# A change to a kernel

A Trainium2 kernel in raw Bass. Each change is traced through the code before it is run; then its result is given, and at the end why.

## The inputs

From the reference program:

~~~python
kernel_name = 'mk_adj_preln_d2_adj_256_c91f43'
~~~

The reference program's inputs, by name, type and shape:

~~~text
x: float32 [16, 1024, 256]
adj: int32 [16, 1024, 1024]
L0_gnn_a_0: float32 [256, 1]
L0_gnn_a_1: float32 [256, 1]
L0_gnn_a_2: float32 [256, 1]
L0_gnn_a_3: float32 [256, 1]
L1_gnn_W: float32 [4, 256, 64]
L1_gnn_a_src: float32 [4, 5, 64]
L1_gnn_a_dst: float32 [4, 5, 64]
L1_gnn_bias: float32 [4, 64]
L1_gnn_ln_gamma: float32 [4, 64]
L1_gnn_ln_beta: float32 [4, 64]
~~~

## The kernel

This version passes the check below. Parts that the changes do not touch are left out, as marked.

~~~python
from contextlib import ExitStack
from itertools import count
import concourse.bass as bass
from concourse import mybir
ALU = mybir.AluOpType
ACT = mybir.ActivationFunctionType
F32 = mybir.dt.float32
F32R = mybir.dt.float32r
BF16 = mybir.dt.bfloat16
I32 = mybir.dt.int32
U8 = mybir.dt.uint8
U32 = mybir.dt.uint32
AX_X = mybir.AxisListType.X
P = 128
B, N, D = 16, 1024, 256
R = N // P
C = D // P
K0 = 4
H, E, T1 = 4, 64, 5
HT = H * T1
WN = D + 2 * HT
WF = D + 2 * H
LN_EPS = 1e-5
HEAD_EPS = 1e-6
SLOPE0, SLOPE1 = 0.2, 0.01
NEG0, NEG1 = -9000000000000000.0, -1000000000.0
BIG = 2.0 ** 90
SPREAD = 40.0
CAP = 44.0
UNITS = R * H
Q_RING = 4
ADJ_RING = 2
TINY = 2.0 ** -100
LIMIT = 2.0 ** 80
HI_LO = ("hi", "lo")
PRODUCTS = ((0, 0), (1, 0), (0, 1))
UNIT_PLAN = [(0, 0)] * 4 + [(0, 8), (4, 4), (4, 4), (4, 0)]
END_PLAN = (2, 2)
class Steps:
    def __init__(self, eng, sem, start=0):
        self.eng, self.sem, self.start, self.n = eng, sem, start, 0
    def did(self, ins):
        ins.then_inc(self.sem, 1)
        self.n += 1
    def settle(self):
        self.eng.wait_ge(self.sem, self.start + self.n)
def constants(nc, ctx, ins):
    sb = lambda name, shape, dt: ctx.enter_context(nc.sbuf_tensor(name, shape, dt))
    sem = lambda name: ctx.enter_context(nc.semaphore(name))
# ... lines 50 to 63 left out
    with ExitStack() as own:
        tb = lambda name, shape, dt: own.enter_context(nc.sbuf_tensor(name, shape, dt))
        pb = lambda name, shape: own.enter_context(nc.psum_tensor(name, shape, F32))
        sm = lambda name: own.enter_context(nc.semaphore(name))
# ... lines 68 to 81 left out
        def _(sp):
            for h in range(H):
                sp.dma_start(wa[:, :, h * E:(h + 1) * E],
                             ins["L1_gnn_W"][h].rearrange("(c p) e -> p c e", p=P)).then_inc(w_in, 16)
            for k_, name in enumerate(["L0_gnn_a_0", "L0_gnn_a_1", "L0_gnn_a_2", "L0_gnn_a_3"]):
                sp.dma_start(aT[:, :, k_:k_ + 1],
                             ins[name].rearrange("(c p) o -> p c o", p=P),
                             allow_slow_non_contiguous=True).then_inc(w_in, 16)
            sp.wait_ge(w_in, 16 * (H + K0))
        @block.scalar
        def _(act):
            for i, name in enumerate(["L1_gnn_a_src", "L1_gnn_a_dst"]):
                act.dma_start(attn_rows[i * HT:(i + 1) * HT, :],
                              ins[name].rearrange("h t e -> (h t) e")).then_inc(attn_in, 16)
            for i, name in enumerate(["L1_gnn_bias", "L1_gnn_ln_gamma", "L1_gnn_ln_beta"]):
                act.dma_start(rows[:, i, :], ins[name].rearrange("(o h) e -> o (h e)", o=1)).then_inc(rows_in, 16)
            act.wait_ge(rows_in, 48)
# ... lines 99 to 157 left out
def general_path(nc, k, ins, out, flag):
    x, adj = ins["x"], ins["adj"]
    ident, aT, wa, bgb, eps = (k[n] for n in ("ident", "aT", "wa", "bgb", "eps"))
    with ExitStack() as ctx:
        sb = lambda name, shape, dt: ctx.enter_context(nc.sbuf_tensor("g_" + name, shape, dt))
        pb = lambda name, shape: ctx.enter_context(nc.psum_tensor("g_" + name, shape, F32))
        sem = lambda name: ctx.enter_context(nc.semaphore("g_" + name))
# ... lines 165 to 175 left out
        S = sb("S", [P, N], F32)
# ... lines 177 to 212 left out
        def stand(signal, value):
            nc.vector.wait_ge(signal, value)
            nc.vector.memset(idle[:], 0.0)
        def guarded(eng, body):
            if flag is None:
                body()
            else:
                need = eng.value_load(flag, min_val=0, max_val=1)
                with eng.If(need > 0):
                    body()
        @block.sync
        def _(sp):
            def body():
                with sp.Fori(0, B) as b:
                    sp.wait_ge(out_stored, b * (16 * R) + 1)
                    sp.dma_start(xs[:], x[b, :, :].rearrange("(r p) d -> p r d", p=P)).then_inc(x_in, 16)
                    for layer in range(2):
                        with sp.Fori(0, R) as t:
                            sp.wait_ge(masked, b * (2 * R) + layer * R + t + 1)
                            sp.dma_start(adj_t[:], adj[b, bass.ts(t, P), :]).then_inc(adj_in, 16)
                            if layer:
                                sp.wait_ge(out_ready, b * R + t + 1)
                                sp.dma_start(out[b, bass.ts(t, P), :], ot[:]).then_inc(out_stored, 16)
                sp.wait_ge(out_stored, 16 * R * B + 1)
            guarded(sp, body)
        @block.gpsimd
        def _(pool):
            def body():
                pool.memset(sel[:], 0.0).then_inc(sel_zero, 1)
                pool.wait_ge(sel_zero, 1)
                pool.affine_select(out=sel[:], in_=sel[:], compare_op=ALU.not_equal, fill=1.0, base=-HT,
                                   pattern=[[-1, HT], [0, P]], channel_multiplier=1).then_inc(sel_ready, 1)
            guarded(pool, body)
        @block.tensor
        def _(pe):
            def transpose_h(n):
                pe.wait_ge(h_ready, n)
                for r in range(R):
                    for c in range(C):
                        last = pe.transpose(ps_e[:, 2 * c + r // 4, (r % 4) * P:(r % 4 + 1) * P],
                                            hs[:, r, c * P:(c + 1) * P], ident[:])
                last.then_inc(hT_psum, 1)
            def transpose_p():
                for j in range(R):
                    last = pe.transpose(ps_t[:, j // 4, (j % 4) * P:(j % 4 + 1) * P],
                                        probs[:, j * P:(j + 1) * P], ident[:])
                return last
# ... lines 260 to 320 left out
            def norm(n):
                act.wait_ge(stats_ready, n)
                act.activation(sd[:], mv[:, :, 1], ACT.Sqrt, bias=eps[:, 0:1]).then_inc(sd_ready, 1)
                act.wait_ge(norm_ready, n)
                for r in range(R):
                    last = act.activation(hs[:, r, :], xs[:, r, :], ACT.Relu,
                                          bias=shift[:, r:r + 1], scale=rstd[:, r:r + 1])
                last.then_inc(h_ready, 1)
# ... lines 329 to 490 left out
def need(eng, signal, value):
    if not isinstance(value, int) or value > 0:
        eng.wait_ge(signal, value)
def plain_path(nc, k, ins, out, flag):
# ... lines 495 to 497 left out
    with ExitStack() as ctx:
        sb = lambda name, shape, dt=F32: ctx.enter_context(nc.sbuf_tensor("f_" + name, shape, dt))
        pb = lambda name, shape, dt=F32: ctx.enter_context(nc.psum_tensor("f_" + name, shape, dt))
# ... lines 501 to 550 left out
        S = {n: ctx.enter_context(nc.semaphore("f_" + n)) for n in (
            "ptlo_ready hlo_ready hlo2_ready hhi_ready "
            "x_in adj0_in adj1_in out_stored "
            "e_ready mt_psum pt_psum o_ready hT_psum h1T_psum pj_ready ut_psum ub_psum unit_done head_psum "
            "pos_ready mt_ready p_ready pt_ready h0_ready h1_ready hT_ready h1T_ready hw_ready ex_ready ut_ready ub_ready nT_ready "
            "t_ready x1_ready x1_step ln1_step st0_ready st1_ready sh0_ready sh1_ready ahT_ready ends_ready arg_ready parts_ready "
            "q_ready head_step head_done y_ready hvar_ready yn_ready tail_step arg_step ln_step worst_ready good_step "
# ... lines 558 to 560 left out
        def passes(eng, one_pass):
            one_pass(0, 0, True, False, False, True)
            one_pass(1, 1, True, True, False, True)
            last = B - 2 if B % 2 == 0 else B - 1
            if last > 2:
                with eng.Fori(2, last, 2) as g:
                    one_pass(g, 0, True, True, True, True)
                    one_pass(g + 1, 1, True, True, True, True)
            for g in range(max(last, 2), B + 2):
                one_pass(g, g % 2, g < B, g <= B, True, g + 1 < B)
        @block.sync
        def _(sp):
            def load_x(g, p):
                need(sp, S["xb_ready"], g - 1)
                need(sp, S["h1_ready"], g - 1)
                sp.dma_start(xs[p][:], x[g, :, :].rearrange("(r p) d -> p r d", p=P)).then_inc(S["x_in"], 16)
            def one_pass(g, p, do0, do1, do2, more):
                for r in range(R):
                    n = g * R + r
                    if do0:
                        need(sp, S["off_ready"], n - ADJ_RING + 1)
                        sp.dma_start(adj_t[r % ADJ_RING][:], adj[g, r * P:(r + 1) * P, :]).then_inc(S[f"adj{r % ADJ_RING}_in"], 16)
                    if r == 6 and more:
                        load_x(g + 1, 1 - p)
                    if r == 6 and do2:
                        need(sp, S["out_ready"], g - 1)
                        sp.dma_start(out[g - 2, :, :].rearrange("(r p) d -> p r d", p=P), y[:]).then_inc(S["out_stored"], 16)
# ... lines 588 to 591 left out
        def _(pe):
            def turn_h(g, p, c):
                if c == 0:
                    need(pe, S["h0_ready"], g + 1)
                    need(pe, S["t_ready"], g * R)
                else:
                    need(pe, S["ahT_ready"], g * 2 * C + 2)
                for r in range(R):
                    last = pe.transpose(e_ps[:, r // 4, (r % 4) * P:(r % 4 + 1) * P], hf[:, r, c * P:(c + 1) * P], ident[:])
                last.then_inc(S["hT_psum"], 1)
            def turn_mask(g, r, turned_u):
                n = g * R + r
                need(pe, S["off_ready"], n + 1)
                need(pe, S["mt_ready"], n)
                need(pe, S["ut_ready"], turned_u)
                for j in range(R):
                    last = pe.transpose(m_ps[:, j * P:(j + 1) * P], off[r % ADJ_RING][:, j * P:(j + 1) * P], identb[:])
                last.then_inc(S["mt_psum"], 1)
# ... lines 610 to 627 left out
            def turn_p(m, r, heads, spread_):
                need(pe, S["p_ready"], m + 1)
                need(pe, S["ptlo_ready"], m)
                need(pe, S["head_done"], heads)
                need(pe, S["ub_ready"], spread_)
                for j in range(R):
                    last = pe.transpose(t_ps[:, j // 4, (j % 4) * P:(j % 4 + 1) * P], ps[r % 2][:, j * P:(j + 1) * P], ident[:])
                last.then_inc(S["pt_psum"], 1)
# ... lines 636 to 642 left out
                        need(pe, S["hlo_ready"], g + 1)
                        need(pe, S["hlo2_ready"], g + 1)
                    for j in range(R):
                        last = pe.matmul(o_ps[:, 0:D], pT[a][:, j, :], hs[b][:, j, :],
                                         start=(i == 0 and j == 0), stop=(i == 2 and j == R - 1))
                last.then_inc(S["o_ready"], 1)
            def turn_h1(g, c):
                if c == 0:
                    need(pe, S["h1_ready"], g + 1)
                    need(pe, S["nT_ready"], g * H)
                else:
                    need(pe, S["h1T_ready"], g * C + 1)
                for r in range(R):
                    last = pe.transpose(n_ps[:, r // 4, (r % 4) * P:(r % 4 + 1) * P], h1[:, r, c * P:(c + 1) * P], ident[:])
                last.then_inc(S["h1T_psum"], 1)
            def project(g):
                need(pe, S["h1T_ready"], g * C + C)
                for r in range(R):
                    if r >= 2:
                        need(pe, S["hw_ready"], g * R + r - 1)
                    for c in range(C):
                        last = pe.matmul(n_ps[:, r % 2, 0:WF], h1T[:, c, r * P:(r + 1) * P], wf[:, c, :],
                                         start=(c == 0), stop=(c == C - 1))
                    last.then_inc(S["pj_ready"], 1)
            def turn_u(g, n):
                need(pe, S["mt_ready"], n)
                need(pe, S["parts_ready"], g + 1)
                for r in range(R):
                    last = pe.transpose(m_ps[0:3 * H, r * P:(r + 1) * P], parts[:, r, :, :].rearrange("p k h -> p (k h)"), identb[:])
                last.then_inc(S["ut_psum"], 1)
            def spread_u(g, m, h):
                if h == 0:
                    need(pe, S["ut_ready"], g + 1)
                    need(pe, S["hw_ready"], g * R + R)
                if h == 1:
                    need(pe, S["ptlo_ready"], m)
                if h == 2:
                    need(pe, S["t_ready"], min(m + 1, B * R) if isinstance(m, int) else m + 1)
                if h == 3:
                    need(pe, S["ub_ready"], g * H + 2)
                for half_ in range(2):
                    last = pe.matmul(spread_in[h][:, half_, :], pick[:, h, :], uT[:, half_ * 512:(half_ + 1) * 512],
                                     start=True, stop=True)
                last.then_inc(S["ub_psum"], 1)
            def unit(g, u):
                h, j = u // R, u % R
                need(pe, S["q_ready"], g * UNITS + u + 1)
                if u == 0:
                    need(pe, S["hb_ready"], g + 1)
                    need(pe, S["ub_ready"], g * H + 1)
                if j == 0:
                    need(pe, S["nT_ready"], g * H + h)
                for half_ in range(2):
                    last = pe.matmul(n_ps[0:E + 1, half_, :], hb[:, j, h, :], qs[u % Q_RING][:, half_ * 512:(half_ + 1) * 512],
                                     start=(j == 0), stop=(j == R - 1))
                last.then_inc(S["unit_done"], 1)
            def turn_head(g, h, m):
                need(pe, S["nT_ready"], g * H + h + 1)
                need(pe, S["ptlo_ready"], m)
                for i in range(R):
                    last = pe.transpose(num()[:, i // 4, i % 4, :], nT[:, i * P:(i + 1) * P], ident[0:E + 1, 0:E + 1])
                last.then_inc(S["head_psum"], 1)
            def one_pass(g, p, do0, do1, do2, more):
                todo = list(range(UNITS)) if do1 else []
                def units(count_):
                    for _ in range(count_ if todo else 0):
                        unit(g - 1, todo.pop(0))
                for r in range(R):
                    n = g * R + r
                    m = n if do0 or (do1 and r == 0) else B * R
                    before = (do0 and r > 0) or (do1 and r == 0)
                    heads = (g - 1) * H - 1 if r == 0 else (g - 1) * H + max(r - 5, 0)
                    if do0 and r != 4:
                        turn_mask(g, r, g if r > 4 else g - 1)
                    if before:
                        turn_p(n - 1, r - 1 if r else R - 1, heads, (g - 1) * H if r < 5 else g * H)
                    if do1 and r == 4:
                        turn_u(g - 1, n if do0 else B * R)
                    if do0:
                        scores(g, p, r)
                    if do0 and r == 4:
                        turn_mask(g, r, g)
                    if do1 and r == 4:
                        spread_u(g - 1, m, 0)
                        spread_u(g - 1, m, 1)
                    if r == 0 and do2:
                        turn_head(g - 2, H - 1, m)
                    if do1:
                        if r == 2:
                            turn_h1(g - 1, 0)
                        if r == 3:
                            project(g - 1)
                        if r >= 5:
                            turn_head(g - 1, r - 5, m)
                    units(UNIT_PLAN[r][0])
                    if before:
                        sum0(n - 1, g if r else g - 1)
                    if do1 and r == 2:
                        turn_h1(g - 1, 1)
                    if do1 and r == 4:
                        spread_u(g - 1, m, 2)
                        spread_u(g - 1, m, 3)
                    units(UNIT_PLAN[r][1])
                for c in range(C):
                    if more:
                        turn_h(g + 1, 1 - p, c)
                    units(END_PLAN[c])
                assert not todo
            turn_h(0, 0, 0)
            turn_h(0, 0, 1)
            passes(pe, one_pass)
        @block.scalar
        def _(act):
            def norm(g, xt, ht, shift_sig, done, rstd, shift, out_free, free_value, rows):
                if 0 in rows:
                    need(act, shift_sig, g + 1)
                    need(act, out_free, free_value)
                for r in rows:
                    last = act.activation(ht[:, r, :], xt[:, r, :], ACT.Relu, bias=shift[:, r:r + 1], scale=rstd[:, r:r + 1])
                if R - 1 in rows:
                    last.then_inc(done, 1)
            def norm0(g, p, rows):
                if 0 in rows:
                    need(act, S["hlo_ready"], g)
                    need(act, S["hlo2_ready"], g)
                norm(g, xs[p], hf, S["sh0_ready"], S["h0_ready"], rstd0, shift0, S["hT_psum"], g * C, rows)
            def split_h(g):
                need(act, S["o_ready"], g * R)
                act.activation(hs[0][:].rearrange("p r d -> p (r d)"), hf[:].rearrange("p r d -> p (r d)"), ACT.Copy)\
                    .then_inc(S["hhi_ready"], 1)
            def norm1(g, p, rows):
                if 0 in rows:
                    need(act, S["q_ready"], g * UNITS)
                norm(g, xs[p], h1, S["sh1_ready"], S["h1_ready"], rstd1, shift1, S["h1T_psum"], g * C, rows)
            def copy_hT(g, c):
                need(act, S["hT_psum"], g * C + c + 1)
                for half_ in range(2):
                    cols = slice(half_ * 512, (half_ + 1) * 512)
                    act.activation(hT[0][:, c, cols], e_ps[:, half_, :], ACT.Copy)
                    act.activation(ahT[0][:, c, cols], e_ps[:, half_, :], ACT.Copy, scale=aT[:, c, 0:1]).then_inc(S["hT_ready"], 1)
            def positive(n):
                need(act, S["e_ready"], n + 1)
                need(act, S["t_ready"], n)
                act.activation(pos[:], flat(e_ps[:]), ACT.Relu, scale=4.0).then_inc(S["pos_ready"], 1)
            def copy_pT(m):
                need(act, S["pt_psum"], m + 1)
                need(act, S["o_ready"], m)
                act.activation(pT[0][:].rearrange("p j i -> p (j i)"), flat(t_ps[:]), ACT.Copy).then_inc(S["pt_ready"], 1)
            def copy_mT(g, p, r):
                need(act, S["mt_psum"], g * R + r + 1)
                if r == 0:
                    need(act, S["q_ready"], (g - 1) * UNITS)
                act.activation(mT[p][:, :, r * P:(r + 1) * P], m_ps[:].rearrange("p (j i) -> p j i", j=R), ACT.Identity,
                               bias=one[:], scale=1.0 / BIG).then_inc(S["mt_ready"], 1)
            def exponent(n, r):
                need(act, S["t_ready"], n + 1)
                need(act, S["x1_ready"], n - 1)
                act.activation(ps[r % 2][:], ps[r % 2][:], ACT.Exp, bias=nm[:, r:r + 1], scale=-1.0,
                               accum_out=rs[r % 2][:]).then_inc(S["p_ready"], 1)
            def copy_h1T(g, c):
                need(act, S["h1T_psum"], g * C + c + 1)
                act.activation(h1T[:, c, :], flat(n_ps[:]), ACT.Copy).then_inc(S["h1T_ready"], 1)
            def copy_hw(g, rows):
                if 0 in rows:
                    need(act, S["y_ready"], g)
                    need(act, S["hbias_ready"], g)
                for r in rows:
                    need(act, S["pj_ready"], g * R + r + 1)
                    act.activation(hw[:, r, :], n_ps[:, r % 2, 0:WF], ACT.Copy).then_inc(S["hw_ready"], 1)
            def factors(g):
                need(act, S["arg_ready"], g + 1)
                need(act, S["unit_done"], g * UNITS)
                act.activation(U[:], argc[:], ACT.Exp).then_inc(S["ex_ready"], 1)
                act.activation(hb[:, :, :, E], argb[:], ACT.Exp).then_inc(S["ex_ready"], 1)
                act.activation(V[:], argb[:], ACT.Exp, scale=-(1.0 - SLOPE1)).then_inc(S["ex_ready"], 1)
            def copy_uT(g):
                need(act, S["ut_psum"], g + 1)
                act.activation(uT[:], m_ps[0:3 * H, :], ACT.Copy).then_inc(S["ut_ready"], 1)
            def copy_u(g, h):
                if h == 0:
                    need(act, S["q_ready"], g * UNITS)
                need(act, S["ub_psum"], g * H + h + 1)
                act.activation(ub[h], flat(spread_in[h][:]), ACT.Copy).then_inc(S["ub_ready"], 1)
            def copy_head(g, h):
                need(act, S["unit_done"], g * UNITS + (h + 1) * R)
                need(act, S["head_psum"], g * H + h)
                act.activation(nT[:], flat(n_ps[0:E + 1]), ACT.Copy).then_inc(S["nT_ready"], 1)
            def one_pass(g, p, do0, do1, do2, more):
                for r in range(R):
                    n = g * R + r
                    if do0 and r == 1:
                        split_h(g)
                    if (do0 and r > 0) or (do1 and r == 0):
                        copy_pT(n - 1)
                    if more and r == 6:
                        norm0(g + 1, 1 - p, range(0, 5))
                    if do1 and r == 4:
                        copy_uT(g - 1)
                    if do0 and r != 4:
                        copy_mT(g, p, r)
                    if do1 and r == 1:
                        norm1(g - 1, 1 - p, range(0, 2))
                    if do0:
                        positive(n)
                    if do0 and r == 4:
                        copy_mT(g, p, r)
                    if do1 and r == 1:
                        norm1(g - 1, 1 - p, range(2, 4))
                    if more and r == 6:
                        norm0(g + 1, 1 - p, range(5, R))
                    if do1 and r == 2:
                        copy_h1T(g - 1, 0)
                    if do1 and r == 3:
                        copy_hw(g - 1, range(2))
                    if do1 and r == 4:
                        for h in range(H):
                            copy_u(g - 1, h)
                    if do0:
                        exponent(n, r)
                    if do1 and r == 1:
                        norm1(g - 1, 1 - p, range(4, R))
                    if do1 and r == 2:
                        copy_h1T(g - 1, 1)
                    if do1 and r == 3:
                        copy_hw(g - 1, range(2, R))
                        factors(g - 1)
                    if do1 and 4 <= r < 7:
                        copy_head(g - 1, r - 4)
                if more:
                    copy_hT(g + 1, 0)
                    copy_hT(g + 1, 1)
                if do1:
                    copy_head(g - 1, H - 1)
            norm0(0, 0, range(R))
            copy_hT(0, 0)
            copy_hT(0, 1)
            passes(act, one_pass)
        @block.vector
        def _(dve):
            def stand(signal, value):
                if isinstance(value, int):
                    need(dve, signal, value)
                else:
                    dve.wait_ge(signal, value)
                    dve.memset(idle[:, bass.ts(next(turns) % 16, 1)], 0.0)
            def aggregate(mvx, stx, st_sig, step, value):
                stand(step, value)
                for r in range(R):
                    last = dve.bn_aggr(mvx[:, r, :], stx[:, r, :])
                last.then_inc(st_sig, 1)
            def shifted(g, mvx, rstd, shift, rstd_sig, sh_sig):
                need(dve, rstd_sig, g + 1)
                dve.scalar_tensor_tensor(shift[:], mvx[:, :, 0], -1.0, rstd[:], ALU.mult, ALU.mult).then_inc(sh_sig, 1)
            def stats0_(g, p):
                need(dve, S["x_in"], g * 16 + 16)
                need(dve, S["h0_ready"], g)
                for r in range(R):
                    last = dve.bn_stats(stats0[:, r, :], xs[p][:, r, :])
                last.then_inc(S["ln_step"], 1)
                aggregate(mv0, stats0, S["st0_ready"], S["ln_step"], g + 1)
            def scale_hT(g, c):
                for half_ in range(2):
                    cols = slice(half_ * 512, (half_ + 1) * 512)
                    need(dve, S["hT_ready"], (g * C + c) * 2 + half_ + 1)
                    dve.tensor_tensor(hT[1][:, c, cols], e_ps[:, half_, :], hT[0][:, c, cols], ALU.subtract)
                    dve.scalar_tensor_tensor(ahT[1][:, c, cols], e_ps[:, half_, :], aT[:, c, 0:1], ahT[0][:, c, cols],
                                             ALU.mult, ALU.subtract).then_inc(S["ahT_ready"], 1)
            def rest_of_p(m):
                need(dve, S["pt_ready"], m + 1)
                dve.tensor_tensor(pT[1][:].rearrange("p j i -> p (j i)"), flat(t_ps[:]),
                                  pT[0][:].rearrange("p j i -> p (j i)"), ALU.subtract).then_inc(S["ptlo_ready"], 1)
            def rest_of_h(g):
                need(dve, S["hhi_ready"], g + 1)
                dve.tensor_tensor(hs[1][:, 0:4, :], hf[:, 0:4, :], hs[0][:, 0:4, :], ALU.subtract).then_inc(S["hlo_ready"], 1)
            def leaky(n, r):
                need(dve, S["pt_psum"], n - 1)
                stand(S["pos_ready"], n + 1)
                dve.tensor_tensor_reduce(ps[r % 2][:], flat(e_ps[:]), pos[:], -SLOPE0, 3.0e38, ALU.add, ALU.min,
                                         nm[:, r:r + 1]).then_inc(S["t_ready"], 1)
            def add0(m, p, r):
                need(dve, S["p_ready"], m + 1)
                dve.reciprocal(rinv[:], rs[r % 2][:]).then_inc(S["x1_step"], 1)
                need(dve, S["o_ready"], m + 1)
                need(dve, S["x1_step"], m + 1)
                dve.scalar_tensor_tensor(xs[p][:, r, :], o_ps[:, 0:D], rinv[:], xs[p][:, r, :], ALU.mult, ALU.add)\
                    .then_inc(S["x1_ready"], 1)
                need(dve, S["x1_ready"], m + 1)
                dve.bn_stats(stats1[:, r, :], xs[p][:, r, :]).then_inc(S["ln1_step"], 1)
            def arguments(g):
                need(dve, S["hw_ready"], g * R + R)
                d = hw[:, :, D + H:WF]
                dve.tensor_reduce(ends[:, 0:H], d.rearrange("p r h -> p h r"), AX_X, ALU.max)
                dve.tensor_reduce(ends[:, H:2 * H], d.rearrange("p r h -> p h r"), AX_X, ALU.min, negate=True).then_inc(S["ends_ready"], 1)
                need(dve, S["all_ready"], g + 1)
                top = all_ends[:, 0:H].unsqueeze(1).broadcast_to([P, R, H])
                dve.tensor_tensor(spread[:, bass.ds(g, 1), :].rearrange("p o h -> p (o h)"), all_ends[:, 0:H], all_ends[:, H:2 * H], ALU.add)\
                    .then_inc(S["good_step"], 1)
                dve.tensor_tensor(argd[:], d, top, ALU.subtract)
                dve.tensor_tensor(argu[:], hw[:, :, D:D + H], top, ALU.add).then_inc(S["arg_step"], 1)
                need(dve, S["arg_step"], g * 5 + 1)
                dve.tensor_scalar(argb[:], argd[:], -CAP, None, ALU.max)
                dve.tensor_scalar(argc[:], argu[:], 1.0 - SLOPE1, CAP, ALU.mult, ALU.min).then_inc(S["arg_ready"], 1)
            def split_u(g):
                need(dve, S["ex_ready"], g * 3 + 3)
                dve.tensor_copy(parts[:, :, 0, :], U[:]).then_inc(S["arg_step"], 1)
                need(dve, S["arg_step"], g * 5 + 2)
                dve.tensor_tensor(rest[:, 0], U[:], parts[:, :, 0, :], ALU.subtract).then_inc(S["arg_step"], 1)
                need(dve, S["arg_step"], g * 5 + 3)
                dve.tensor_copy(parts[:, :, 1, :], rest[:, 0]).then_inc(S["arg_step"], 1)
                need(dve, S["arg_step"], g * 5 + 4)
                dve.tensor_tensor(rest[:, 1], rest[:, 0], parts[:, :, 1, :], ALU.subtract).then_inc(S["arg_step"], 1)
                need(dve, S["arg_step"], g * 5 + 5)
                dve.tensor_copy(parts[:, :, 2, :], rest[:, 1]).then_inc(S["parts_ready"], 1)
            def weigh(g, p, u):
                h, j = u // R, u % R
                if j == 0:
                    need(dve, S["ub_ready"], g * H + h + 1)
                if u == 0:
                    need(dve, S["mt_ready"], g * R + R)
                need(dve, S["unit_done"], g * UNITS + u - Q_RING + 1)
                dve.scalar_tensor_tensor(qs[u % Q_RING][:], ub[h], V[:, j, h:h + 1], mT[p][:, j, :], ALU.max, ALU.mult)\
                    .then_inc(S["q_ready"], 1)
            def head(g, h):
                need(dve, S["head_psum"], g * H + h + 1)
                dve.tensor_scalar(nsum[:].rearrange("p (a r) -> p a r", a=2), num()[:, :, :, E], TINY, None, ALU.max)\
                    .then_inc(S["head_step"], 1)
                need(dve, S["head_step"], (g * H + h) * 2 + 1)
                dve.reciprocal(ninv[:], nsum[:]).then_inc(S["head_step"], 1)
                if h == 0:
                    need(dve, S["out_stored"], g * 16)
                need(dve, S["head_step"], (g * H + h) * 2 + 2)
                dve.tensor_tensor(y[:, :, h * E:(h + 1) * E].rearrange("p (a r) e -> p a r e", a=2), num()[:, :, :, 0:E],
                                  ninv[:].rearrange("p (a r) -> p a r", a=2).unsqueeze(3).broadcast_to([P, 2, 4, E]), ALU.mult)\
                    .then_inc(S["head_done"], 1)
            def add1(g):
                need(dve, S["head_done"], g * H + H)
                dve.scalar_tensor_tensor(y[:], y[:], 0.0, hw[:, :, 0:D], ALU.max, ALU.add).then_inc(S["y_ready"], 1)
            def tail_stats(g, rows):
                if 0 in rows:
                    need(dve, S["y_ready"], g + 1)
                for i in range(rows[0] * H, (rows[-1] + 1) * H):
                    last = dve.bn_stats(hst[:, i, :], y[:, i // H, (i % H) * E:(i % H + 1) * E])
                if R - 1 in rows:
                    last.then_inc(S["tail_step"], 1)
            def tail_variance(g):
                need(dve, S["tail_step"], g * 4 + 1)
                dve.tensor_tensor(hsum[:], hst[:, :, 1], hst[:, :, 4], ALU.add)
                dve.tensor_tensor(hdif[:], hst[:, :, 1], hst[:, :, 4], ALU.subtract)
                dve.tensor_tensor(hm2[:], hst[:, :, 2], hst[:, :, 5], ALU.add).then_inc(S["tail_step"], 1)
                need(dve, S["tail_step"], g * 4 + 2)
                dve.scalar_tensor_tensor(hsq[:], hdif[:], 0.25, hdif[:], ALU.mult, ALU.mult).then_inc(S["tail_step"], 1)
                need(dve, S["tail_step"], g * 4 + 3)
                dve.scalar_tensor_tensor(hvar[:], hm2[:], 1.0 / E, hsq[:], ALU.mult, ALU.add).then_inc(S["hvar_ready"], 1)
            wide = lambda a: a[:].unsqueeze(2).broadcast_to([P, R * H, E])
            ye = y[:].rearrange("p r (h e) -> p (r h) e", h=H)
            def tail_centre(g):
                dve.scalar_tensor_tensor(ye, wide(hsum), -0.5, ye, ALU.mult, ALU.add).then_inc(S["tail_step"], 1)
            def tail_norm(g):
                need(dve, S["hrstd_ready"], g + 1)
                need(dve, S["tail_step"], g * 4 + 4)
                dve.tensor_tensor(ye, ye, wide(hrstd), ALU.mult).then_inc(S["yn_ready"], 1)
            def one_pass(g, p, do0, do1, do2, more):
                todo = list(range(UNITS)) if do1 else []
                def units(count_):
                    for _ in range(count_ if todo else 0):
                        weigh(g - 1, 1 - p, todo.pop(0))
                for r in range(R):
                    n = g * R + r
                    if (do0 and r > 2) or (do1 and r == 0):
                        rest_of_p(n - 1)
                    units(UNIT_PLAN[r][0])
                    if do0:
                        leaky(n, r)
                    if do1 and r >= 5:
                        head(g - 1, r - 5)
                    if do2 and r == 0:
                        head(g - 2, H - 1)
                    ahead = min(UNIT_PLAN[r][1], Q_RING) if r < R - 1 else len(todo)
                    units(ahead)
                    if do1 and r == 3:
                        arguments(g - 1)
                        split_u(g - 1)
                    if (do0 and r > 0) or (do1 and r == 0):
                        add0(n - 1, p if r else 1 - p, r - 1 if r else R - 1)
                    if do1 and r == 0:
                        need(dve, S["h1_ready"], g - 1)
                        aggregate(mv1, stats1, S["st1_ready"], S["ln1_step"], g * R)
                    if do0 and r == 0:
                        rest_of_h(g)
                        rest_of_p(n)
                    if do2 and r == 0:
                        add1(g - 2)
                    if do1 and r == 0:
                        shifted(g - 1, mv1, rstd1, shift1, S["rstd1_ready"], S["sh1_ready"])
                    if do2 and r == 0:
                        tail_stats(g - 2, range(0, 2))
                    if do2 and r == 1:
                        tail_stats(g - 2, range(2, 4))
                    if do0 and r == 1:
                        rest_of_p(n)
                    if do2 and r == 1:
                        tail_stats(g - 2, range(4, R))
                        tail_variance(g - 2)
                    if do2 and r == 2:
                        tail_centre(g - 2)
                    if do2 and r == 2:
                        tail_norm(g - 2)
                    if r == 5 and more:
                        stats0_(g + 1, 1 - p)
                    units(UNIT_PLAN[r][1] - ahead if r < R - 1 else 0)
                    if r == 5 and more:
                        shifted(g + 1, mv0, rstd0, shift0, S["rstd0_ready"], S["sh0_ready"])
                if do0:
                    stand(S["t_ready"], g * R + R)
                    dve.tensor_reduce(worst[:, bass.ds(g, 1)], nm[:], AX_X, ALU.max, apply_absolute_value=True)\
                        .then_inc(S["worst_ready"], 1)
                for c in range(C):
                    if more:
                        scale_hT(g + 1, c)
            stats0_(0, 0)
            shifted(0, mv0, rstd0, shift0, S["rstd0_ready"], S["sh0_ready"])
            scale_hT(0, 0)
            scale_hT(0, 1)
            passes(dve, one_pass)
            dve.wait_ge(S["worst_ready"], B)
            dve.wait_ge(S["good_step"], B)
            dve.tensor_scalar(good[:, 0:B], worst[:], LIMIT, None, ALU.is_lt)
            dve.tensor_scalar(good[:, B:], spread[:].rearrange("p g h -> p (g h)"), SPREAD, None, ALU.is_le).then_inc(S["good_step"], 1)
            dve.wait_ge(S["good_step"], B + 1)
            dve.tensor_reduce(bad[:, 0:1], good[:], AX_X, ALU.min).then_inc(S["good_step"], 1)
            dve.wait_ge(S["good_step"], B + 2)
            dve.tensor_scalar(bad[:, 0:1], bad[:, 0:1], -1.0, 1.0, ALU.mult, ALU.add).then_inc(S["good_step"], 1)
            dve.wait_ge(S["bad_ready"], 1)
            dve.tensor_copy(flag, bad[0:1, 1:2])
        @block.gpsimd
        def _(pool):
            def stand(signal, value):
                if isinstance(value, int):
                    need(pool, signal, value)
                else:
                    pool.wait_ge(signal, value)
                    pool.tensor_tensor(idle_p[:, bass.ts(next(turns) % 16, 1)], one[:], one[:], ALU.add)
            def inverse_root(g, var, eps_col, signal, ve, ve_ready, out_, ready, n):
                need(pool, signal, g + 1)
                pool.tensor_tensor(ve[:], var, eps[:, eps_col:eps_col + 1].broadcast_to([P, n]), ALU.add).then_inc(ve_ready, 1)
                need(pool, ve_ready, g + 1)
                pool.tensor_tensor(out_[:], ve[:], half[:, 0:n], ALU.pow).then_inc(ready, 1)
            def root0(g):
                inverse_root(g, mv0[:, :, 1], 0, S["st0_ready"], var0, S["var0_ready"], rstd0, S["rstd0_ready"], R)
            def missing(n, g, r):
                need(pool, S["e_ready"], n - ADJ_RING + 1)
                need(pool, S["mt_psum"], n - ADJ_RING + 1)
                stand(S[f"adj{r % ADJ_RING}_in"], g * (16 * R // ADJ_RING) + (r // ADJ_RING + 1) * 16)
                pool.tensor_scalar(off[r % ADJ_RING][:], adj_t[r % ADJ_RING][:].bitcast(U32), BIG, -BIG, ALU.mult, ALU.add)\
                    .then_inc(S["off_ready"], 1)
            by_head = lambda a: a.rearrange("p r (h e) -> p r h e", h=H)
            over_rows = lambda i: bgb[:, i, :].unsqueeze(1).broadcast_to([P, R, D])
            def ends_all(g):
                stand(S["ends_ready"], g + 1)
                pool.partition_all_reduce(all_ends[:], ends[:], P, bass.bass_isa.ReduceOp.max).then_inc(S["all_ready"], 1)
            def add_bias(g):
                need(pool, S["unit_done"], g * UNITS)
                need(pool, S["hw_ready"], g * R + R)
                pool.tensor_tensor(hb[:, :, :, 0:E], by_head(hw[:, :, 0:D]), by_head(over_rows(0)), ALU.add).then_inc(S["hbias_ready"], 1)
            def weigh_h(g):
                need(pool, S["ex_ready"], g * 3 + 2)
                need(pool, S["hbias_ready"], g + 1)
                pool.tensor_tensor(hb[:, :, :, 0:E], hb[:, :, :, 0:E], hb[:, :, :, E:E + 1].broadcast_to([P, R, H, E]), ALU.mult)\
                    .then_inc(S["hb_ready"], 1)
            def residual(g, p):
                need(pool, S["out_ready"], g)
                need(pool, S["x1_ready"], g * R + R)
                pool.tensor_tensor(xb[:], xs[p][:], over_rows(2), ALU.add).then_inc(S["xb_ready"], 1)
            def tail_gamma(g):
                need(pool, S["yn_ready"], g + 1)
                pool.tensor_tensor(y[:], y[:], over_rows(1), ALU.mult).then_inc(S["yg_ready"], 1)
            def tail_add(g):
                need(pool, S["yg_ready"], g + 1)
                need(pool, S["xb_ready"], g + 1)
                pool.tensor_tensor(y[:], y[:], xb[:], ALU.add).then_inc(S["out_ready"], 1)
            def one_pass(g, p, do0, do1, do2, more):
                for r in range(R):
                    n = g * R + r
                    if do0 and (r + 1 < R or more):
                        missing(n + 1, g if r + 1 < R else g + 1, (r + 1) % R)
                    if do1 and r == 0:
                        inverse_root(g - 1, mv1[:, :, 1], 0, S["st1_ready"], var1, S["var1_ready"], rstd1, S["rstd1_ready"], R)
                    if do0 and r == 0:
                        need(pool, S["hhi_ready"], g + 1)
                        pool.tensor_tensor(hs[1][:, 4:R, :], hf[:, 4:R, :], hs[0][:, 4:R, :], ALU.subtract).then_inc(S["hlo2_ready"], 1)
                    if do2 and r == 2:
                        inverse_root(g - 2, hvar[:], 1, S["hvar_ready"], hve, S["hve_ready"], hrstd, S["hrstd_ready"], R * H)
                    if do2 and r == 3:
                        tail_gamma(g - 2)
                        tail_add(g - 2)
                    if do1 and r == 3:
                        ends_all(g - 1)
                        add_bias(g - 1)
                        weigh_h(g - 1)
                    if do1 and r == 5:
                        residual(g - 1, 1 - p)
                    if more and r == 5:
                        root0(g + 1)
            root0(0)
            missing(0, 0, 0)
            passes(pool, one_pass)
            pool.wait_ge(S["good_step"], B + 3)
            pool.partition_all_reduce(bad[:, 1:2], bad[:, 0:1], P, bass.bass_isa.ReduceOp.max).then_inc(S["bad_ready"], 1)
def program(nc, ins, out):
    with ExitStack() as ctx:
        k = constants(nc, ctx, ins)
        flag = ctx.enter_context(nc.sbuf_tensor("flag", [1, 1], I32))[:]
        plain_path(nc, k, ins, out, flag)
        general_path(nc, k, ins, out, flag)
_INS = ["x", "adj", "L0_gnn_a_0", "L0_gnn_a_1", "L0_gnn_a_2", "L0_gnn_a_3", "L1_gnn_W", "L1_gnn_a_src",
        "L1_gnn_a_dst", "L1_gnn_bias", "L1_gnn_ln_gamma", "L1_gnn_ln_beta"]
def kernel(**inputs):
    import numpy as _np
    import concourse.bacc as _bacc
    from concourse import mybir as _mybir
    from concourse.bass_utils import run_bass_kernel_spmd as _run
    nc = _bacc.Bacc("TRN2", target_bir_lowering=False, num_devices=1)
    arrays, aps = {}, {}
    for name in _INS:
        a = _np.ascontiguousarray(inputs[name])
        arrays[f"in_{name}"] = a
        aps[name] = nc.dram_tensor(f"in_{name}", a.shape, _mybir.dt.from_np(a.dtype), kind="ExternalInput").ap()
    out = nc.dram_tensor("out_0", (B, N, D), F32, kind="ExternalOutput").ap()
    program(nc, aps, out)
    r = _run(nc, [arrays], core_ids=[0])
    return r.results[0]["out_0"]
~~~

## The check

Each version is built for the chip and then run in the instruction-level simulator with its race detector on. The run must end, and the outputs must be finite and agree with the reference within bounds. A version can fail by a data race, a semaphore race, a deadlock, NaN or inf, wrong values, a read of memory that it has not written, or a refusal by the build. The simulator fills memory that was never written with NaN and refuses most reads of bytes that still belong to an earlier tile.

## Change 1, to the kernel above

~~~diff
--- before.py
+++ after.py
@@ -840,14 +840,12 @@
                         copy_uT(g - 1)
                     if do0 and r != 4:
                         copy_mT(g, p, r)
-                    if do1 and r == 1:
-                        norm1(g - 1, 1 - p, range(0, 2))
                     if do0:
                         positive(n)
                     if do0 and r == 4:
                         copy_mT(g, p, r)
                     if do1 and r == 1:
-                        norm1(g - 1, 1 - p, range(2, 4))
+                        norm1(g - 1, 1 - p, range(0, 2))
                     if more and r == 6:
                         norm0(g + 1, 1 - p, range(5, R))
                     if do1 and r == 2:
@@ -860,7 +858,7 @@
                     if do0:
                         exponent(n, r)
                     if do1 and r == 1:
-                        norm1(g - 1, 1 - p, range(4, R))
+                        norm1(g - 1, 1 - p, range(2, R))
                     if do1 and r == 2:
                         copy_h1T(g - 1, 1)
                     if do1 and r == 3:
@@ -1017,6 +1015,12 @@
                         head(g - 1, r - 5)
                     if do2 and r == 0:
                         head(g - 2, H - 1)
+                    if do2 and r == 1:
+                        add1(g - 2)
+                    if do2 and r == 2:
+                        tail_stats(g - 2, range(4, R))
+                    if do2 and r == 3:
+                        tail_norm(g - 2)
                     ahead = min(UNIT_PLAN[r][1], Q_RING) if r < R - 1 else len(todo)
                     units(ahead)
                     if do1 and r == 3:
@@ -1025,28 +1029,19 @@
                     if (do0 and r > 0) or (do1 and r == 0):
                         add0(n - 1, p if r else 1 - p, r - 1 if r else R - 1)
                     if do1 and r == 0:
-                        need(dve, S["h1_ready"], g - 1)
                         aggregate(mv1, stats1, S["st1_ready"], S["ln1_step"], g * R)
                     if do0 and r == 0:
                         rest_of_h(g)
                         rest_of_p(n)
-                    if do2 and r == 0:
-                        add1(g - 2)
                     if do1 and r == 0:
                         shifted(g - 1, mv1, rstd1, shift1, S["rstd1_ready"], S["sh1_ready"])
-                    if do2 and r == 0:
-                        tail_stats(g - 2, range(0, 2))
                     if do2 and r == 1:
-                        tail_stats(g - 2, range(2, 4))
+                        tail_stats(g - 2, range(0, 4))
                     if do0 and r == 1:
                         rest_of_p(n)
-                    if do2 and r == 1:
-                        tail_stats(g - 2, range(4, R))
+                    if do2 and r == 2:
                         tail_variance(g - 2)
-                    if do2 and r == 2:
                         tail_centre(g - 2)
-                    if do2 and r == 2:
-                        tail_norm(g - 2)
                     if r == 5 and more:
                         stats0_(g + 1, 1 - p)
                     units(UNIT_PLAN[r][1] - ahead if r < R - 1 else 0)
@@ -1134,15 +1129,16 @@
                         inverse_root(g - 2, hvar[:], 1, S["hvar_ready"], hve, S["hve_ready"], hrstd, S["hrstd_ready"], R * H)
                     if do2 and r == 3:
                         tail_gamma(g - 2)
-                        tail_add(g - 2)
                     if do1 and r == 3:
                         ends_all(g - 1)
                         add_bias(g - 1)
                         weigh_h(g - 1)
+                    if do2 and r == 4:
+                        tail_add(g - 2)
+                    if more and r == 5:
+                        root0(g + 1)
                     if do1 and r == 5:
                         residual(g - 1, 1 - p)
-                    if more and r == 5:
-                        root0(g + 1)
             root0(0)
             missing(0, 0, 0)
             passes(pool, one_pass)
~~~

### Trace

1. The diff, in order.
 - ACT: `norm1(g - 1, ...)` at r=1 is regrouped. Rows 0-1 move behind `positive(n)` and rows 2-7 behind `exponent`. It touches h1, xs, sh1_ready and h1_ready.
 - DVE, before the units: `add1(g - 2)` moves from r=0 to r=1, `tail_stats` rows 4-7 to r=2, and `tail_norm` to r=3. They touch y, hw, hst, y_ready, tail_step and yn_ready.
 - DVE: `need(dve, S["h1_ready"], g - 1)` before `aggregate(mv1, ...)` is removed (mv1, shift1, rstd1).
 - DVE: `tail_stats` rows 0-3 at r=1; `tail_variance` and `tail_centre` at r=2.
 - Pool: `tail_add(g - 2)` moves from r=3 to r=4, and `root0(g + 1)` now stands before `residual(g - 1, 1 - p)` at r=5 (y, xb, var0, rstd0, out_ready, xb_ready).

2. ACT regrouping. Row 0 still carries the waits, and the group `range(2, R)` contains R-1=7, so `last.then_inc(done, 1)` fires once. `exponent(n, 1)` needs t_ready from `leaky`, which precedes every moved DVE item in trip r=1. No cycle arises here.

3. Does removing the h1_ready wait let `shifted(g - 1)` overwrite shift1 while `norm1(g - 2)` still reads it? In pass g-1 at r=3, DVE ran `arguments(g - 2)`, which waits `hw_ready` at (g-2)*8+8. `copy_hw` waits pj_ready; `project` waits h1T_ready; `copy_h1T` waits h1T_psum; `turn_h1(g - 2, 0)` waits h1_ready at g-1. That chain reaches DVE before pass g. For g=1 the old value was 0, so no wait was emitted. Pool's rstd1 write follows `st1_ready`, so it inherits the chain. Closed.

4. `add1(g - 2)` at r=1 reads hw. `copy_hw(g - 1)` at r=3 waits `S["y_ready"]` at g-1, which is exactly the count after `add1(g - 2)`. `tail_stats` on rows 0-3 waits y_ready at g-1 after `add1` in the same trip.

5. tail_step per image: stats 1, variance 2, centre 1, making 4, as the constants expect. `tail_variance` waits through g*4+3 before `tail_centre`, which covers hsum. `tail_norm` at r=3 waits hrstd_ready. Pool produces that at r=2 from hvar_ready, which DVE raises late in r=2. Pool has already issued `missing(n + 1)` for r=3 by then, so DVE r=2 is not held by it. `tail_gamma` at pool r=3 gets yn_ready from `tail_norm`, which precedes `arguments`, so `ends_all` follows. No cycle.

6. `tail_add` at r=4 waits xb_ready at g-1, raised by `residual(g - 2)` in the previous pass. `residual(g - 1)` waits out_ready at g-1, raised at r=4. Both are consistent.

7. Can `root0(g + 1)` finish before `residual(g - 1)` is issued? `root0` runs `need(pool, signal, g + 1)` on st0_ready, so for image g+1 it needs g+2. That comes from `stats0_(g + 1, 1 - p)` on DVE at r=5, whose first line is `need(dve, S["x_in"], g * 16 + 16)`. With the image number g+1, that is (g+2)*16.

8. Pass 0: `root0(1)` needs x_in 32. SP at r=6 calls `load_x(1, 1)`, with xb_ready and h1_ready values of 0, so both waits are skipped. There is no residual because do1 is false. Pass 0 goes through.

9. Pass 1, r=5: Pool reaches `root0(2)` and waits st0_ready at 3. DVE `stats0_(2, 0)` waits x_in at 48. The third load is `load_x(2, 0)` on SP at r=6, whose first line is `need(sp, S["xb_ready"], g - 1)` with g=2, hence 1. The only increment of xb_ready is in `residual`, and the first one, `residual(0, 0)`, now stands behind `root0(2)` on Pool.

10. Is there another source? x_in is raised only inside `load_x` in the printed code. The SP lines after `one_pass` are left out; the start needs the load of image 0, while image 1 is loaded by pass 0. The printed loads thus reach 32, short of 48. Each engine stream waits in order, so Pool cannot pass the blocked wait to reach `residual`. The cycle is Pool `root0(2)`, DVE `stats0_(2)`, SP `load_x(2)`, Pool `residual(0)`.

11. Weighing: the moved tail work and the dropped h1_ready wait close by steps 3 to 6. The swapped Pool pair forms a cycle on every schedule in pass 1, before any output is stored. The forecast is a hang.

Verdict before the run: it deadlocks (chance of passing: 3 in 100).

### Result

The version deadlocked.

~~~text
DeadlockException: Deadlock detected!
simulate(): machine quiescent with 24 timeline(s) still parked — deadlock:
  core 0 I-1505: parked on SemWait { wait: SyncWait { sync_type: semaphore, id: 109, ant_name: Some("f_ptlo_ready"), wait_mode: sem_ge_imm, wait_value: Some(14), wait_reg: None }, receive_overhead_ns: 29 }
  core 0 I-195: parked on SemWait { wait: SyncWait { sync_type: semaphore, id: 172, ant_name: Some("f_xb_ready"), wait_mode: sem_ge_imm, wait_value: Some(1), wait_reg: None }, receive_overhead_ns: 0 }
  core 0 I-5561: parked on SemWait { wait: SyncWait { sync_type: semaphore, id: 147, ant_name: Some("f_sh0_ready"), wait_mode: sem_ge_imm, wait_value: Some(3), wait_reg: None }, receive_overhead_ns: 4 }
  core 0 I-6779: parked on SemWait { wait: SyncWait { sync_type: semaphore, id: 113, ant_name: Some("f_x_in"), wait_mode: sem_ge_imm, wait_value: Some(48), wait_reg: None }, receive_overhead_ns: 11 }
[cut]
~~~

## Trying a fix

Steps 9 and 10 found it: `f_xb_ready` at 1 is SP's `load_x(2, 0)`, `f_x_in` at 48 is DVE's `stats0_(2, 0)`; the message is cut before Pool. `load_x` overwrites what `residual` reads, so its wait must stay; `residual` must precede `root0`.

~~~diff
--- before.py
+++ after.py
@@ -1136,8 +1136,8 @@
                     if do2 and r == 4:
                         tail_add(g - 2)
+                    if do1 and r == 5:
+                        residual(g - 1, 1 - p)
                     if more and r == 5:
                         root0(g + 1)
-                    if do1 and r == 5:
-                        residual(g - 1, 1 - p)
             root0(0)
             missing(0, 0, 0)
~~~

In pass 1, `residual(0, 0)` now raises `xb_ready` before `root0(2)` waits, so SP can load image 2 and DVE can raise `st0_ready`. `tail_add` at r=4 still precedes `residual`, so `out_ready` is supplied in order. The remaining risk is a second fault in the moved tail work or the dropped `h1_ready` wait, which the hang in pass 1 would have hidden; the printed waits close both, so a pass is likely. Chance of passing: 88 in 100.

The patched version passed the check.

The run confirms that restoring `residual` before `root0` at r=5 cures the hang, with no added wait. The patch gives up one part of the change, the early issue of `root0(g + 1)`; the moved tail work, the regrouped `norm1` and the dropped `h1_ready` wait stay. They passed together, so no one of them is proven alone, and the patched version was not run on a chip.

## Why change 1 failed

An engine's stream stops at an unmet wait. Here Pool waits in `root0(2)` for `st0_ready`, which DVE raises, and the `xb_ready` increment that SP needs before DVE can go on stands behind that wait on Pool. Before the change, issuing `residual` first protected these lines. A chip run would hang too, since these are real semaphore waits; the Trainium skill's page on debugging hangs lists an unsatisfiable set of semaphore waits among the usual causes.

The trace in hindsight. The forecast was right, and steps 7 to 10 decided it.

Step 10 allowed for left-out SP lines after `one_pass`; the message shows that no unseen load released the wait.

The hang in pass 1 left steps 3 to 6 untested in later passes. The patched version keeps those moves and ran to the end, which agrees with those steps, though it tests them only together.

To carry over. When two calls on one in-order engine are swapped, follow the wait of the call now first through the other engines, with real semaphore values, and check that no link needs an increment made by the call now second.
